# A change to a kernel

A Trainium2 kernel in Tile for eight cores. Each change is traced through the code before it is run; then its result is given, and at the end why.

## The inputs

From the reference program:

~~~python
kernel_name = 'mk_adaln_d1_jaxref_r4_eddf33'
~~~

The reference program's inputs, by name, type and shape, before any split over the cores:

~~~text
L0_attn_x: bfloat16 [16, 1024, 256]
L0_attn_q_w: bfloat16 [256, 256]
L0_attn_q_b: bfloat16 [256]
L0_attn_k_w: bfloat16 [256, 256]
L0_attn_k_b: bfloat16 [256]
L0_attn_v_w: bfloat16 [256, 256]
L0_attn_v_b: bfloat16 [256]
L0_attn_o_w: bfloat16 [256, 256]
L0_attn_o_b: bfloat16 [256]
L0_ffn_w_gate: bfloat16 [704, 256]
L0_ffn_w_up: bfloat16 [704, 256]
L0_ffn_w_down: bfloat16 [256, 704]
L0_c: bfloat16 [16, 256]
L0_wmod: bfloat16 [256, 1536]
~~~

## The kernel

This version passes the check below.

~~~python
import numpy as np
import concourse.bass as bass
import concourse.tile as tile
from concourse import mybir
from contextlib import ExitStack
F32 = mybir.dt.float32
BF = mybir.dt.bfloat16
F16 = mybir.dt.float16
I32 = mybir.dt.int32
I16 = mybir.dt.int16
ACT = mybir.ActivationFunctionType
OP = mybir.AluOpType
X = mybir.AxisListType.X
D, H, HD, S, I = 256, 16, 16, 1024, 704
CR = 63
def input_shard_spec():
    ax = ("core_a", "core_b", "hbm")
    return {
        "L0_attn_x": (ax, None, None),
        "L0_c": (ax, None),
        "L0_ffn_w_gate": (ax, None),
        "L0_ffn_w_up": (ax, None),
        "L0_ffn_w_down": (ax, None),
    }
def _consts(nc):
    slopes = np.array([(2.0 ** -0.5) * (2.0 ** -0.5) ** i for i in range(H)], np.float32)
    pos = np.arange(S, dtype=np.float32)
    ali = slopes[:, None] * pos[None, :]
    hi = ali.astype(np.float16)
    lo = (ali - hi.astype(np.float32)).astype(np.float16)
    kaug = np.zeros((2, 2, 16, 8, 512), np.float16)
    qaug = np.zeros((2, 16, 8, 512), np.float16)
    for h in range(H):
        for c in range(2):
            kaug[c, h % 2, 0, h // 2] = hi[h, 512 * c:512 * c + 512]
            kaug[c, h % 2, 1, h // 2] = lo[h, 512 * c:512 * c + 512]
            kaug[c, h % 2, 15, h // 2] = 1.0
        qaug[h % 2, 0, h // 2] = 1.0
        qaug[h % 2, 1, h // 2] = 1.0
    p = np.arange(64)[:, None]
    f = np.arange(128)[None, :]
    B = -60000.0
    msk = np.stack([np.where(f > p, B, 0.0), np.where(f > p + 64, B, 0.0),
                    np.where(p > f, B, 0.0), np.where(p + 64 > f, B, 0.0)], 1)
    msk = np.concatenate([msk, msk], 0).astype(np.float16)
    i64 = np.concatenate([np.eye(64), np.eye(64)], 0).astype(np.float16)
    c = {}
    c["kaug"] = nc.inline_tensor(kaug, name="c_kaug")
    c["qaug"] = nc.inline_tensor(qaug, name="c_qaug")
    c["msk"] = nc.inline_tensor(msk, name="c_msk")
    c["i64"] = nc.inline_tensor(i64, name="c_i64")
    c["id32"] = nc.inline_tensor(np.eye(128, dtype=np.float32), name="c_id32")
    c["id16"] = nc.inline_tensor(np.eye(128, dtype=np.float16), name="c_id16")
    c["nid16"] = nc.inline_tensor((-np.eye(128)).astype(np.float16), name="c_nid16")
    return c
class _Plan:
    def __init__(self):
        self.t = {"PE": 0.0, "ACT": 0.0, "DVE": 0.0, "POOL": 0.0}
        self.ready = {}
        self.last = {}
        self.cur = "main"
    def add(self, eng, cost, lat):
        same = self.last.get(self.cur) == eng and eng != "POOL"
        t0 = self.t[eng] if same else max(self.t[eng], self.ready.get(self.cur, 0.0))
        self.last[self.cur] = eng
        self.t[eng] = t0 + cost
        self.ready[self.cur] = t0 + cost + lat
def _n(ap):
    n = 1
    for d in ap.shape[1:]:
        n *= d
    return n
class _Eng:
    def __init__(self, eng, plan, key):
        self._e, self._p, self._k = eng, plan, key
    def __getattr__(self, name):
        f = getattr(self._e, name)
        if name in ("dma_start", "remote_dma_broadcast_einops"):
            return f
        p, k = self._p, self._k
        def call(*a, **kw):
            out = a[0]
            n = _n(out)
            if k == "PE":
                n = _n(kw["rhs"]) if "rhs" in kw else _n(out)
                half = kw.get("tile_position") is not None
                p.add(k, max(0.025, n * 0.0006) * (0.5 if half else 1.0), 0.15)
            elif k == "ACT":
                p.add(k, n * 0.000833 + 0.08, 0.15)
            elif k == "DVE":
                if name == "tensor_reduce":
                    c = _n(a[1]) * 0.00104 + 0.065
                elif name == "reciprocal":
                    c = n * 0.0083 + 0.06
                elif n < 100:
                    c = 0.07
                elif name == "tensor_scalar":
                    c = n * 0.0004 + 0.07
                elif out.dtype == F16:
                    c = n * 0.0007 + 0.06
                else:
                    c = n * 0.00104 + 0.07
                p.add(k, c, 0.08)
            else:
                c = n * 0.0011 + 0.25 if name == "tensor_scalar" else n * 0.0021 + 0.1
                p.add(k, c, 0.15)
            return f(*a, **kw)
        return call
def kernel(tc, ins, outs):
    nc = tc.nc
    plan = _Plan()
    V, G, A, PE = (_Eng(e, plan, k) for e, k in ((nc.vector, "DVE"), (nc.gpsimd, "POOL"), (nc.scalar, "ACT"), (nc.tensor, "PE")))
    SP = nc.sync
    consts = _consts(nc)
    x_in, c_in = ins["L0_attn_x"], ins["L0_c"]
    out = outs[0]
    with ExitStack() as es:
        cp = es.enter_context(tc.sbuf_pool(name="const", bufs=1))
        bp = es.enter_context(tc.sbuf_pool(name="batch", bufs=2))
        wp = es.enter_context(tc.sbuf_pool(name="work", bufs=2))
        pp = es.enter_context(tc.sbuf_pool(name="pexp", bufs=6))
        stp = es.enter_context(tc.psum_pool(name="st", bufs=3))
        op = es.enter_context(tc.psum_pool(name="acc", bufs=1))
        xp = es.enter_context(tc.psum_pool(name="mxp", bufs=2))
        mp = es.enter_context(tc.psum_pool(name="misc", bufs=2))
        def ps(shape, dt=F32):
            return mp.tile(shape, dt, name="mps", tag="mps")
        cs = cp.tile([2, D], BF, name="cs")
        SP.dma_start(cs[:], c_in[:, :])
        xs = []
        for b in range(2):
            xt = cp.tile([128, 8, D], BF, name=f"xt{b}")
            xs.append(xt)
        def load_x(b, q):
            SP.dma_start(xs[b][:, 4 * q:4 * q + 4, :], x_in[b, 512 * q:512 * q + 512, :].rearrange("(t p) f -> p t f", p=128))
        load_x(0, 0)
        wm = cp.tile([128, 2, 6 * D], BF, name="wm")
        A.dma_start(wm[:], ins["L0_wmod"].rearrange("(k p) f -> p k f", p=128))
        id32 = cp.tile([128, 128], F32, name="id32")
        id16 = cp.tile([128, 128], F16, name="id16")
        nid16 = cp.tile([128, 128], F16, name="nid16")
        msk = cp.tile([128, 4, 128], F16, name="msk")
        i64 = cp.tile([128, 64], F16, name="i64")
        A.dma_start(id32[:], consts["id32"][:, :])
        SP.dma_start(id16[:], consts["id16"][:, :])
        wns = {}
        for nm in ("k", "q", "v", "o"):
            wn = wp.tile([128, 2, D], BF, name="wn", bufs=2)
            (A if nm in "qk" else SP).dma_start(wn[:], ins[f"L0_attn_{nm}_w"].rearrange("(k p) f -> p k f", p=128))
            wns[nm] = wn
        bcol = cp.tile([128, 3, 2], BF, name="bcol")
        for i, nm in enumerate(("q", "k", "v")):
            SP.dma_start(bcol[:, i, :], ins[f"L0_attn_{nm}_b"].rearrange("(k p) -> p k", p=128))
        SP.dma_start(nid16[:], consts["nid16"][:, :])
        SP.dma_start(msk[:], consts["msk"][:, :, :])
        SP.dma_start(i64[:], consts["i64"][:, :])
        idb = cp.tile([128, 128], BF, name="idb")
        V.tensor_copy(idb[:], id16[:])
        zero = cp.tile([128, 136], F16, name="zero")
        V.memset(zero[:], 0.0)
        QA, KA, VA = {}, {}, {}
        def alloc_attn(b, c):
            qa = bp.tile([128, 8, 512], F16, name="QA", bufs=2)
            ka = bp.tile([128, 8, 512], F16, name="KA", bufs=3)
            va = bp.tile([128, 4, H, HD + 1], F16, name="VA", bufs=4)
            for j in range(2):
                SP.dma_start(qa[64 * j + 48:64 * j + 64, :, :], consts["qaug"][j, :, :, :])
                SP.dma_start(ka[64 * j + 48:64 * j + 64, :, :], consts["kaug"][c, j, :, :, :])
            G.memset(va[:, :, :, HD:HD + 1], 1.0)
            QA[b, c], KA[b, c], VA[b, c] = qa, ka, va
        ct = cp.tile([2, D], F32, name="ct")
        A.activation(ct[:], cs[:], ACT.Tanh, scale=0.5)
        V.scalar_tensor_tensor(ct[:], ct[:], 1.0, cs[:], op0=OP.add, op1=OP.mult)
        c2 = ct
        V.tensor_scalar(c2[:], ct[:], 128.0, None, op0=OP.mult)
        sT = cp.tile([128, 2, 2], F32, name="sT")
        p0 = ps([128, 2, 2])
        for k in range(2):
            PE.transpose(p0[:, k, :], c2[:, 128 * k:128 * k + 128], id32[0:2, 0:2])
        V.tensor_copy(sT[:], p0[:])
        sH = cp.tile([128, 2, 2], F16, name="sH")
        sL = cp.tile([128, 2, 2], F16, name="sL")
        V.tensor_copy(sH[:], sT[:])
        V.tensor_sub(sL[:], sT[:], sH[:])
        modT = cp.tile([128, 4, 2], F32, name="modT")
        for m in range(4):
            p0 = ps([128, 2])
            n = 0
            for k in range(2):
                for s_ in (sH, sL):
                    PE.matmul(p0[:], lhsT=wm[:, k, 128 * m:128 * m + 128], rhs=s_[:, k, :], start=n == 0, stop=n == 3)
                    n += 1
            V.tensor_scalar(modT[:, m, :], p0[:], 1.0 / 256, 1.0 if m >= 2 else 0.0, op0=OP.mult, op1=OP.add)
        ones = cp.tile([128, 128], F16, name="ones")
        V.memset(ones[:], 1.0)
        wT = {}
        def load_wT(nm):
            t = cp.tile([128, 2, D], BF, name=f"w{nm}T")
            p0 = ps([128, 2, D], BF)
            for k in range(2):
                for m in range(2):
                    PE.transpose(p0[:, k, 128 * m:128 * m + 128], wns[nm][:, m, 128 * k:128 * k + 128], idb[:])
            if nm == "q":
                A.activation(t[:], p0[:], ACT.Copy, scale=0.25)
            else:
                A.activation(t[:], p0[:], ACT.Copy)
            wT[nm] = t
        for nm in ("k", "q", "v"):
            load_wT(nm)
        bc32 = cp.tile([128, 3, 2], F32, name="bc32")
        V.tensor_copy(bc32[:], bcol[:])
        V.tensor_scalar(bc32[:, 0, :], bcol[:, 0, :], 0.25, None, op0=OP.mult)
        def ln_acc(mv, tiles, a, e):
            for i in range(a, e):
                st6 = wp.tile([128, 6], F32, name="st6", bufs=4)
                V.bn_stats(st6[:], tiles[i])
                V.bn_aggr(mv[:, i, :], st6[:])
        def ln_fin(mv, nt):
            v = wp.tile([128, 4], F32, name="lnv")
            y = wp.tile([128, 4], F32, name="lny")
            a = wp.tile([128, 4], F32, name="lna")
            nb = wp.tile([128, 4], F32, name="lnb")
            V.tensor_scalar(v[:, :nt], mv[:, :nt, 1], 1e-5, None, op0=OP.add)
            V.tensor_scalar(y[:, :nt].bitcast(I32), v[:, :nt].bitcast(I32), 1, None, op0=OP.logical_shift_right)
            V.tensor_scalar(y[:, :nt].bitcast(I32), y[:, :nt].bitcast(I32), -1.0, float(0x5F3759DF), op0=OP.mult, op1=OP.add)
            for _ in range(3):
                V.tensor_tensor(a[:, :nt], y[:, :nt], y[:, :nt], op=OP.mult)
                V.scalar_tensor_tensor(a[:, :nt], a[:, :nt], -0.5, v[:, :nt], op0=OP.mult, op1=OP.mult)
                V.scalar_tensor_tensor(y[:, :nt], a[:, :nt], 1.5, y[:, :nt], op0=OP.add, op1=OP.mult)
            V.scalar_tensor_tensor(nb[:, :nt], mv[:, :nt, 0], -1.0, y[:, :nt], op0=OP.mult, op1=OP.mult)
            return y, nb
        qk_ready = set()
        used = [0]
        pend1, pend2 = [], []
        freed = []
        def acq(k=0):
            while True:
                for t in [t for t in freed if t <= plan.t["PE"]]:
                    freed.remove(t)
                    used[0] -= 1
                if used[0] < (1 if pend1 else 2):
                    break
                yield
            used[0] += 1
        def rel(k=0):
            freed.append(plan.ready[plan.cur])
        def qkv(b, hf):
            sc = nc.dram_tensor(f"sc{b}{hf}", [2, 2, 256, 512], F16)
            tl = [xs[b][:, 4 * hf + t, :] for t in range(4)]
            mv = wp.tile([128, 4, 2], F32, name="mv", bufs=4)
            ln_acc(mv, tl, 0, 2)
            yield
            ln_acc(mv, tl, 2, 4)
            yield
            r, nb = ln_fin(mv, 4)
            hH = bp.tile([128, 2, 512], F16, name="hH")
            hL = bp.tile([128, 2, 512], F16, name="hL", bufs=1)
            nh = [wp.tile([128, 2, D], F32, name="hx", bufs=4) for _ in range(2)]
            for t in range(4):
                G.tensor_scalar(nh[t // 2][:, t % 2, :], tl[t], r[:, t:t + 1], nb[:, t:t + 1], op0=OP.mult, op1=OP.add)
            yield
            yield
            for k in range(2):
                yield from acq()
                p0 = ps([128, 512])
                for t in range(4):
                    PE.transpose(p0[:, 128 * t:128 * t + 128], nh[t // 2][:, t % 2, 128 * k:128 * k + 128], id32[:])
                yield
                h32 = wp.tile([128, 512], F32, name="h32")
                A.activation(hH[:, k, :], p0[:], ACT.Identity, bias=modT[:, k, b:b + 1], scale=modT[:, 2 + k, b:b + 1])
                A.activation(h32[:], p0[:], ACT.Identity, bias=modT[:, k, b:b + 1], scale=modT[:, 2 + k, b:b + 1])
                rel()
                G.tensor_sub(hL[:, k, :], h32[:], hH[:, k, :])
                yield
            alloc_attn(b, hf)
            for nm, dst, i in (("k", KA[b, hf], 1), ("q", QA[b, hf], 0)):
                for m in range(2):
                    hi = wp.tile([128, 512], F16, name="hi", bufs=3)
                    lo = wp.tile([128, 512], F16, name="lo", bufs=3)
                    yield from acq()
                    p0 = ps([128, 512])
                    nn = 0
                    for s_ in (hH, hL):
                        for k in range(2):
                            PE.matmul(p0[:], lhsT=wT[nm][:, k, 128 * m:128 * m + 128], rhs=s_[:, k, :], start=nn == 0, stop=nn == 3)
                            nn += 1
                    yield
                    bias = bc32[:, i, m:m + 1]
                    A.activation(hi[:], p0[:], ACT.Identity, bias=bias)
                    if (b, hf) == (0, 0):
                        V.scalar_tensor_tensor(lo[:], p0[:], bias, hi[:], op0=OP.add, op1=OP.subtract)
                    else:
                        f32 = wp.tile([128, 512], F32, name="h32")
                        A.activation(f32[:], p0[:], ACT.Identity, bias=bias)
                        G.tensor_sub(lo[:], f32[:], hi[:])
                    rel()
                    SP.dma_start(sc[i, 0, 128 * m:128 * m + 128, :], hi[:])
                    SP.dma_start(sc[i, 1, 128 * m:128 * m + 128, :], lo[:])
                    yield
                for s_, w in enumerate((0, 1, 0) if nm == "k" else (0, 0, 1)):
                    for j in range(2):
                        (A if (b, hf) == (0, 0) and j else SP).dma_start(dst[64 * j + 16 * s_:64 * j + 16 * s_ + 16, :, :],
                                     sc[i, w, :, :].rearrange("(g j d) c -> j d g c", j=2, d=16)[j])
            for t2 in range(2):
                yield from acq()
                p0 = ps([128, 2, D])
                for t in range(2):
                    for k in range(2):
                        o = 128 * (2 * t2 + t)
                        PE.matmul(p0[:, t, :], lhsT=hH[:, k, o:o + 128], rhs=wT["v"][:, k, :], start=k == 0, stop=k == 1)
                yield
                A.activation(VA[b, hf][:, 2 * t2:2 * t2 + 2, :, 0:HD], p0[:].rearrange("p t (h d) -> p t h d", d=HD), ACT.Copy)
                rel()
                yield
            qk_ready.add((b, hf))
        def max_ops(b, c, g):
            qa = QA[b, c]
            W = c + 1
            mx = wp.tile([128, 2, 4, W], F32, name=f"mx{c}", bufs=4)
            out_ = []
            def op(t, cc, j):
                nk = 512 if cc < c else 128 * (t + 1)
                last = cc == c
                px = xp.tile([128, 512], F32, name="xps")
                o = 64 * j
                PE.matmul(px[:, :nk], lhsT=qa[o:o + CR, g, 128 * t:128 * t + 128], rhs=KA[b, cc][o:o + CR, g, 0:nk],
                          start=True, stop=not last, tile_position=(o, 0), skip_group_check=True)
                if last:
                    for u in range(2):
                        PE.matmul(px[:, nk - 128 + 64 * u:nk - 64 + 64 * u], lhsT=msk[o:o + 64, 2 + u, :], rhs=i64[o:o + 64, :],
                                  start=False, stop=u == 1, tile_position=(o, 0), skip_group_check=True)
                V.tensor_reduce(mx[:, j, t, cc:cc + 1], px[:, :nk], axis=X, op=OP.max)
            def fin0():
                m16 = wp.tile([128, 8], F16, name="m16", bufs=6)
                if W == 1:
                    V.tensor_copy(m16[:], mx[:].rearrange("p j t w -> p (j t w)"))
                else:
                    V.tensor_tensor(m16[:].rearrange("p (j t) -> p j t", j=2), mx[:, :, :, 0], mx[:, :, :, 1], op=OP.max)
                return m16
            def fin1(m16):
                pT = ps([8, 128])
                PE.matmul(pT[:], lhsT=m16[:], rhs=nid16[:], start=True, stop=True)
                return pT
            def fin2(pT):
                mT = wp.tile([8, 128], F16, name="mT")
                V.tensor_copy(mT[:], pT[:])
                for j in range(2):
                    SP.dma_start(qa[64 * j + CR:64 * j + CR + 1, g, :], mT[4 * j:4 * j + 4, :])
            return [(op, t, cc, j) for t in range(4) for cc in range(W) for j in range(2)], fin0, fin1, fin2
        Os, Ps, Abs = {}, {}, {}
        def qk_exp(b, c, g, kt):
            qa = QA[b, c]
            q0 = max(0, 128 * kt - 512 * c)
            n = 512 - q0
            ka = KA[b, kt // 4]
            kc = 128 * (kt % 4)
            sts = [stp.tile([128, 512], F32, name="sps") for j in range(2)]
            PE.matmul(sts[0][:], lhsT=id16[:], rhs=msk[:].rearrange("p a b -> p (a b)"), start=True, stop=True, skip_group_check=True)
            for j in range(2):
                o = 64 * j
                PE.matmul(sts[j][:, :n], lhsT=ka[o:o + 64, g, kc:kc + 128], rhs=qa[o:o + 64, g, q0:512],
                          start=True, stop=kt < 4 * c, tile_position=(o, 0), skip_group_check=True)
            if kt >= 4 * c:
                for u in range(2):
                    for j in range(2):
                        o = 64 * j
                        PE.matmul(sts[j][:, 64 * u:64 * u + 64], lhsT=msk[o:o + 64, u, :], rhs=i64[o:o + 64, :], start=False,
                                  stop=u == 1, tile_position=(o, 0), skip_group_check=True)
            pj = []
            for j in range(2):
                P = pp.tile([128, 512], BF, name="P")
                A.activation(P[:, :n], sts[j][:, :n], ACT.Exp)
                pj.append(P)
            Ps[b, c, g, kt] = pj
        def pv(b, c, g, kt):
            q0 = max(0, 128 * kt - 512 * c)
            if kt == 0:
                O = op.tile([128, 4, 2, HD + 1], F32, name="O")
                Os[b, c, g] = O
                PE.matmul(O[:].rearrange("p a b c -> p (a b c)"), lhsT=zero[:, 0:128], rhs=zero[:, 0:136], start=True, stop=False, skip_group_check=True)
            O = Os[b, c, g]
            pj = Ps.pop((b, c, g, kt))
            for j in range(2):
                for qt in range(q0 // 128, 4):
                    off = 128 * qt - q0
                    PE.matmul(O[:, qt, j, :], lhsT=pj[j][:, off:off + 128], rhs=VA[b, kt // 4][:, kt % 4, 2 * g + j, :],
                              start=False, stop=kt == 4 * c + qt, skip_group_check=True)
            if kt == 4 * c + 3:
                Ab = Abs[b, c]
                R = wp.tile([128, 4, 2], F32, name="R")
                V.reciprocal(R[:], O[:, :, :, HD])
                V.tensor_tensor(Ab[:, :, 32 * g:32 * g + 32].rearrange("p t (j d) -> p t j d", j=2), O[:, :, :, 0:HD],
                                R[:].unsqueeze(3).broadcast_to([128, 4, 2, HD]), op=OP.mult)
        C22 = float(2 ** 22)
        def quant32(src, dst, P, nb):
            mx = wp.tile([128, 32], F32, name="qmx", bufs=4)
            rs = wp.tile([128, 32], F32, name="qrs", bufs=4)
            V.tensor_reduce(mx[:P, :nb], src, axis=X, op=OP.max, apply_absolute_value=True)
            yield
            V.tensor_scalar(mx[:P, :nb], mx[:P, :nb], (1.0 + 2.0 ** -22) / 6.0, 1e-12, op0=OP.mult, op1=OP.max)
            yield
            V.reciprocal(rs[:P, :nb], mx[:P, :nb])
            y = wp.tile([128, 32, 16], F32, name="qy", bufs=4)
            m = wp.tile([128, 32, 16], F32, name="qm", bufs=4)
            q = y
            G.tensor_tensor(y[:P, :nb], src, rs[:P, :nb].unsqueeze(2).broadcast_to([P, nb, 16]), op=OP.mult)
            yield
            yield
            V.tensor_scalar(m[:P, :nb].bitcast(I32), y[:P, :nb].bitcast(I32), 0x7F800000, None, op0=OP.bitwise_and)
            yield
            V.tensor_scalar(m[:P, :nb], m[:P, :nb], 1.0, 1.5 * C22, op0=OP.max, op1=OP.mult)
            G.tensor_tensor(y[:P, :nb], y[:P, :nb], m[:P, :nb], op=OP.add)
            G.tensor_tensor(q[:P, :nb], y[:P, :nb], m[:P, :nb], op=OP.subtract)
            G.tensor_tensor(dst, q[:P, :nb], mx[:P, :nb].unsqueeze(2).broadcast_to([P, nb, 16]), op=OP.mult)
            yield
            yield
            yield
        def quant16(src, dst, nb):
            mx = wp.tile([128, 44], F32, name="hmx", bufs=4)
            rs = wp.tile([128, 44], F32, name="hrs", bufs=4)
            V.tensor_reduce(mx[:, :nb], src, axis=X, op=OP.max, apply_absolute_value=True)
            yield
            V.tensor_scalar(mx[:, :nb], mx[:, :nb], 1.0 / 6.0, 1e-12, op0=OP.mult, op1=OP.max)
            yield
            V.reciprocal(rs[:, :nb], mx[:, :nb])
            y = wp.tile([128, 44, 16], F16, name="hy", bufs=4)
            m = wp.tile([128, 44, 16], F16, name="hm", bufs=4)
            G.tensor_tensor(y[:, :nb], src, rs[:, :nb].unsqueeze(2).broadcast_to([128, nb, 16]), op=OP.mult)
            yield
            yield
            V.tensor_scalar(m[:, :nb].bitcast(I16), y[:, :nb].bitcast(I16), 0x7C00, None, op0=OP.bitwise_and)
            yield
            V.tensor_scalar(m[:, :nb], m[:, :nb], 1.0, 768.0, op0=OP.max, op1=OP.mult)
            yield
            V.tensor_tensor(y[:, :nb], y[:, :nb], m[:, :nb], op=OP.add)
            yield
            V.tensor_tensor(y[:, :nb], y[:, :nb], m[:, :nb], op=OP.subtract)
            G.tensor_tensor(dst, y[:, :nb], mx[:, :nb].unsqueeze(2).broadcast_to([128, nb, 16]), op=OP.mult)
            yield
            yield
        NW = 2 * 88 * 2 + 6 * 32
        wall = cp.tile([128, 8, NW], F16, name="wall")
        def ffn_weights():
            wmine = cp.tile([128, NW], F16, name="wmine")
            G.memset(wmine[:], 0.0)
            for i, nm in enumerate(("gate", "up")):
                wn = wp.tile([88, D], BF, name="fwn")
                SP.dma_start(wn[:], ins[f"L0_ffn_w_{nm}"][:, :])
                wq = wp.tile([88, D], F16, name="fwq")
                yield from quant32(wn[:].rearrange("p (a e) -> p a e", e=16), wq[:].rearrange("p (a e) -> p a e", e=16), 88, 16)
                yield from acq()
                p0 = ps([128, 2, 88], F16)
                for k in range(2):
                    PE.transpose(p0[:, k, :], wq[:, 128 * k:128 * k + 128], id16[:88, :88])
                yield
                V.tensor_copy(wmine[:, 176 * i:176 * i + 176], p0[:].rearrange("p k n -> p (k n)"))
                rel()
                yield
            wn = wp.tile([32, I], BF, name="fwn2", bufs=1)
            SP.dma_start(wn[:], ins["L0_ffn_w_down"][:, :])
            wq = wp.tile([32, I], F16, name="fwq2", bufs=1)
            for u in range(2):
                sl = slice(352 * u, 352 * u + 352)
                yield from quant32(wn[:, sl].rearrange("p (a e) -> p a e", e=16), wq[:, sl].rearrange("p (a e) -> p a e", e=16), 32, 22)
            yield from acq()
            p0 = ps([128, 6, 32], F16)
            for k in range(6):
                P = 128 if k < 5 else 64
                PE.transpose(p0[:P, k, :], wq[:, 128 * k:128 * k + P], id16[:32, :32])
            yield
            V.tensor_copy(wmine[:, 352:352 + 160], p0[:, 0:5, :].rearrange("p k n -> p (k n)"))
            V.tensor_copy(wmine[:64, 512:544], p0[:64, 5, :])
            rel()
            yield
            stack = ExitStack()
            cc = stack.enter_context(tc.collective(replica_groups=[list(range(8))], shared_outs=[wall[:]], sems=1))
            (recv,) = cc.sems
            yield
            cc.remote_dma_broadcast_einops(wall[:], wmine[:], remote_sem=recv, repeat="R p f -> S p R f")
            for _ in range(12):
                yield
            cc.wait_inc(recv, 16, acquire=[wall[:]])
            stack.close()
            wall_ok[0] = True
            yield
        wall_ok = [False]
        def w_gu(i, k, q):
            return wall[:, 2 * q:2 * q + 2, 176 * i + 88 * k:176 * i + 88 * k + 88]
        rowmod, woG, boG = {}, [], []
        def rowmods():
            sHB = wp.tile([128, 2, 2, 128], F16, name="xq", bufs=4)
            sLB = wp.tile([128, 2, 2, 128], F16, name="xq", bufs=4)
            sH32 = cp.tile([128, 2, 2], F32, name="sH32")
            sL32 = cp.tile([128, 2, 2], F32, name="sL32")
            G.tensor_copy(sH32[:], sH[:])
            G.tensor_copy(sL32[:], sL[:])
            for k in range(2):
                for b in range(2):
                    G.tensor_scalar(sHB[:, k, b, :], ones[:], sH32[:, k, b:b + 1], None, op0=OP.mult)
                    G.tensor_scalar(sLB[:, k, b, :], ones[:], sL32[:, k, b:b + 1], None, op0=OP.mult)
            for b in range(2):
                for sec, nm in ((2, "ga"), (3, "sb"), (4, "cb"), (5, "gb")):
                    yield from acq()
                    p0 = ps([128, D])
                    n = 0
                    for k in range(2):
                        for s_ in (sHB, sLB):
                            PE.matmul(p0[:], lhsT=s_[:, k, b, :], rhs=wm[:, k, D * sec:D * sec + D], start=n == 0, stop=n == 3)
                            n += 1
                    yield
                    t = cp.tile([128, D], F32, name=f"{nm}{b}")
                    if nm == "sb":
                        A.activation(t[:], p0[:], ACT.Copy, scale=1.0 / 256)
                    elif nm == "cb":
                        A.activation(t[:], p0[:], ACT.Copy, scale=1.0 / 256, bias=1.0)
                    else:
                        sg = wp.tile([128, D], F32, name="y0", bufs=3)
                        mg = wp.tile([128, D], F32, name="y0", bufs=3)
                        A.activation(t[:], p0[:], ACT.Copy, scale=1.0 / 256)
                        V.tensor_scalar(sg[:], t[:], 0.0, 2.0, op0=OP.is_ge, op1=OP.mult)
                        V.scalar_tensor_tensor(mg[:], t[:], -1.0, t[:], op0=OP.mult, op1=OP.max)
                        V.tensor_scalar(mg[:], mg[:], 0.25, None, op0=OP.max)
                        V.scalar_tensor_tensor(t[:], sg[:], -1.0, mg[:], op0=OP.add, op1=OP.mult)
                    rowmod[nm, b] = t
                    rel()
                    yield
            yield from acq()
            load_wT("o")
            rel()
            obr = cp.tile([1, D], BF, name="obr")
            SP.dma_start(obr[:], ins["L0_attn_o_b"][:].unsqueeze(0))
            one1 = cp.tile([1, 128], BF, name="one1")
            V.memset(one1[:], 1.0)
            bvB = cp.tile([128, 2, 128], BF, name="bvB")
            for k in range(2):
                G.tensor_scalar(bvB[:, k, :], ones[:], bc32[:, 2, k:k + 1], None, op0=OP.mult)
            yield from acq()
            pbo = ps([128, D])
            PE.matmul(pbo[:], lhsT=one1[:], rhs=obr[:], start=True, stop=False)
            for k in range(2):
                PE.matmul(pbo[:], lhsT=bvB[:, k, :], rhs=wT["o"][:, k, :], start=False, stop=k == 1)
            for b in range(2):
                t = wp.tile([128, D], F32, name="y0", bufs=3)
                V.tensor_tensor(t[:], pbo[:], rowmod["ga", b][:], op=OP.mult)
                bh = cp.tile([1, D], F16, name=f"boH{b}")
                bl = cp.tile([1, D], F16, name=f"boL{b}")
                V.tensor_copy(bh[:], t[0:1, :])
                V.tensor_sub(bl[:], t[0:1, :], bh[:])
                hl = cp.tile([2, D], F16, name=f"boG{b}")
                SP.dma_start(hl[0:1, :], bh[:])
                SP.dma_start(hl[1:2, :], bl[:])
                boG.append(hl)
            rel()
            yield
            for b in range(2):
                wo = cp.tile([128, 2, D], F16, name=f"woG{b}")
                for k in range(2):
                    G.tensor_tensor(wo[:, k, :], wT["o"][:, k, :], rowmod["ga", b][:], op=OP.mult)
                woG.append(wo)
                yield
        def bcn(t, n):
            return t[:].unsqueeze(1).broadcast_to([128, n, D])
        def ffn(b, c, t0, n, pa=None, bk=0):
            pa = pa or ps
            Ab = Abs[b, c]
            x1 = bp.tile([128, 2, D], F32, name="x1", bufs=4)
            yield from acq(bk)
            pT = pa([128, 2, 2, 128], F16)
            for t in range(n):
                for k in range(2):
                    PE.transpose(pT[:, t, k, :], Ab[:, t0 + t, 128 * k:128 * k + 128], id16[:])
            yield
            aT = bp.tile([128, 2, 2, 128], F16, name="aT", bufs=3)
            A.activation(aT[:, :n], pT[:, :n], ACT.Copy)
            rel(bk)
            yield
            yield from acq(bk)
            p0 = pa([128, 2, D])
            for t in range(n):
                PE.matmul(p0[:, t, :], lhsT=idb[:], rhs=xs[b][:, 4 * c + t0 + t, :], start=True, stop=False)
                PE.matmul(p0[:, t, :], lhsT=ones[0:2, :], rhs=boG[b][:], start=False, stop=False)
                for k in range(2):
                    PE.matmul(p0[:, t, :], lhsT=aT[:, t, k, :], rhs=woG[b][:, k, :], start=False, stop=k == 1)
            yield
            A.activation(x1[:, :n, :], p0[:, :n, :], ACT.Copy)
            rel(bk)
            yield
            mv = wp.tile([128, 4, 2], F32, name="mv", bufs=4)
            ln_acc(mv, [x1[:, t, :] for t in range(n)], 0, n)
            yield
            r, nb = ln_fin(mv, n)
            h2 = wp.tile([128, 2, D], F32, name="hx", bufs=4)
            for t in range(n):
                G.tensor_scalar(h2[:, t, :], x1[:, t, :], r[:, t:t + 1], nb[:, t:t + 1], op0=OP.mult, op1=OP.add)
            G.tensor_tensor(h2[:, :n], h2[:, :n], bcn(rowmod["cb", b], n), op=OP.mult)
            G.tensor_tensor(h2[:, :n], h2[:, :n], bcn(rowmod["sb", b], n), op=OP.add)
            yield
            yield
            yield
            xq = wp.tile([128, 2, D], F16, name="xq", bufs=4)
            yield from quant32(h2[:, :n].rearrange("p t (a e) -> p (t a) e", e=16), xq[:, :n].rearrange("p t (a e) -> p (t a) e", e=16), 128, 16 * n)
            yield from acq(bk)
            pT = pa([128, 2, 2, 128], F16)
            for t in range(n):
                for k in range(2):
                    PE.transpose(pT[:, t, k, :], xq[:, t, 128 * k:128 * k + 128], id16[:])
            yield
            xT = bp.tile([128, 2, 2, 128], F16, name="xT", bufs=4)
            A.activation(xT[:, :n], pT[:, :n], ACT.Copy)
            rel(bk)
            yield
            ym = bp.tile([128, 2, D], BF, name="ym", bufs=4)
            yms[b, c, t0] = ym
            hhs = {}
            def gu(t):
                hh = wp.tile([128, I], F16, name="hh", bufs=4)
                hhs[t] = hh
                for q in range(4):
                    yield from acq(bk)
                    pg = pa([128, 2, 176])
                    for i in range(2):
                        for k in range(2):
                            PE.matmul(pg[:, i, :].rearrange("p (r n) -> p r n", r=2), lhsT=xT[:, t, k, :], rhs=w_gu(i, k, q), start=k == 0, stop=k == 1)
                    yield
                    th = wp.tile([128, 176], F32, name="th")
                    A.activation(th[:], pg[:, 0, :], ACT.Tanh, scale=0.5)
                    V.scalar_tensor_tensor(th[:], th[:], 1.0, pg[:, 0, :], op0=OP.add, op1=OP.mult)
                    V.tensor_tensor(hh[:, 176 * q:176 * q + 176], th[:], pg[:, 1, :], op=OP.mult)
                    rel(bk)
                    yield
            def rest(t):
                hq = hhs[t]
                yield from quant16(hhs[t][:].rearrange("p (a e) -> p a e", e=16), hq[:].rearrange("p (a e) -> p a e", e=16), 44)
                yield from acq(bk)
                pT2 = pa([128, 6, 128], F16)
                for k in range(6):
                    P = 128 if k < 5 else 64
                    PE.transpose(pT2[:P, k, :], hq[:, 128 * k:128 * k + P], id16[:])
                yield
                hT = wp.tile([128, 6, 128], F16, name="hT", bufs=4)
                A.activation(hT[:, 0:5, :], pT2[:, 0:5, :], ACT.Copy)
                A.activation(hT[:64, 5, :], pT2[:64, 5, :], ACT.Copy)
                rel(bk)
                yield
                yield from acq(bk)
                p0 = pa([128, D])
                for k in range(6):
                    P = 128 if k < 5 else 64
                    PE.matmul(p0[:].rearrange("p (r n) -> p r n", r=8), lhsT=hT[:P, k, :], rhs=wall[:P, :, 352 + 32 * k:384 + 32 * k], start=k == 0, stop=k == 5)
                yield
                y0 = wp.tile([128, D], F32, name="y0", bufs=3)
                A.activation(y0[:], p0[:], ACT.Copy, scale=0.5)
                rel(bk)
                G.tensor_tensor(y0[:], y0[:], rowmod["gb", b][:], op=OP.mult)
                G.tensor_tensor(ym[:, t, :], y0[:], x1[:, t, :], op=OP.add)
            yield from gu(0)
            if n == 1:
                yield from rest(0)
            else:
                a, e = gu(1), rest(0)
                while a or e:
                    if a and next(a, 1):
                        a = None
                    if e and next(e, 1):
                        e = None
                    yield
                yield from rest(1)
            ready.append((b, c, t0, n))
        yms, ready = {}, []
        def gathers():
            while True:
                if not ready:
                    yield
                    continue
                b, c, t0, ns = ready.pop(0)
                ym = yms[b, c, t0]
                every = nc.dram_tensor(f"ev{b}{c}{t0}", [8, 128, ns * D], BF)
                stack = ExitStack()
                cc = stack.enter_context(tc.collective(replica_groups=[list(range(8))], shared_outs=[every[:, :, :]], sems=1))
                (recv,) = cc.sems
                yield
                cc.remote_dma_broadcast_einops(every[:, :, :], ym[:, :ns, :].rearrange("p t f -> p (t f)"), remote_sem=recv, repeat="R p f -> S R p f")
                for _ in range(10 if not tail[0] else 0):
                    yield
                cc.wait_inc(recv, 16, acquire=[every[:, :, :]])
                stack.close()
                r0 = 512 * c + 128 * t0
                for r in range(8):
                    SP.dma_start(out[2 * r + b, r0:r0 + 128 * ns, :].rearrange("(t p) f -> p t f", p=128), every[r, :, :].rearrange("p (t f) -> p t f", f=D))
                yield
        tail = [False]
        def run(*gens):
            for g_ in gens:
                yield from g_
        def waitfor(cond):
            while not cond():
                yield
        def lazy(f, *a):
            yield from f(*a)
        steps = [(b, c, g, kt) for b in range(2) for c in range(2) for g in range(8) for kt in range(4 * c + 4)]
        first = {}
        for i, (b, c, g, kt) in enumerate(steps):
            if kt == 0:
                first[b, c, g] = i
        LAT = 14
        load_x(0, 1)
        plan.cur = "P"
        for _ in qkv(0, 0):
            plan.t["PE"] = max(plan.t.values()) + 0.1
        load_x(1, 0)
        load_x(1, 1)
        done_chunks = set()
        att = lambda b, c: (lambda: (b, c) in done_chunks)
        maxq = []
        groups = [(b, c, g) for b in range(2) for c in range(2) for g in range(8)]
        gi = [0]
        def pull_group():
            b, c, g = groups[gi[0]]
            gi[0] += 1
            ops, fin0, fin1, fin2 = max_ops(b, c, g)
            ln, S0 = 4 * c + 4, first[b, c, g]
            for k, o in enumerate(ops):
                maxq.append([S0 - LAT - ln + (k + 1) * ln / len(ops), o, (b, c, g, fin0, fin1, fin2) if k == len(ops) - 1 else None])
        crow = {}
        def max_fin(force=False):
            if pend2 and (force or plan.ready["fin"] <= plan.t["PE"]):
                plan.cur = "fin"
                key, f, pT = pend2.pop(0)
                f(pT)
                rel()
                crow[key] = plan.ready["fin"] + 2.9
                return True
            for t in [t for t in freed if t <= plan.t["PE"]]:
                freed.remove(t)
                used[0] -= 1
            if pend1 and not pend2 and used[0] < 2 and (force or pend1[0][3] <= plan.t["PE"]):
                key, f1, f2, _, m16 = pend1.pop(0)
                plan.cur = "fin"
                plan.ready["fin"] = 0.0
                used[0] += 1
                pend2.append((key, f2, f1(m16)))
                return True
            return False
        ring = [0.0, 0.0]
        def do_max(i, force=False):
            if not maxq:
                if gi[0] == len(groups) or groups[gi[0]][:2] not in qk_ready:
                    return False
                pull_group()
            if len(pend1) >= 3 or maxq[0][0] > i or not (force or ring[0] <= plan.t["PE"]):
                return False
            plan.cur = "mx"
            plan.ready["mx"] = ring.pop(0)
            _, (f, *arg), fin = maxq.pop(0)
            f(*arg)
            ring.append(plan.ready["mx"])
            if fin:
                m16 = fin[3]()
                pend1.append((fin[:3], fin[4], fin[5], plan.ready["mx"], m16))
            return True
        pro = run(rowmods(), ffn_weights(), qkv(0, 1))
        plan.cur = "P"
        while do_max(-10, True):
            while max_fin(True):
                pass
            plan.cur = "P"
            plan.t["PE"] = max(plan.t.values()) + 0.1
            for _ in range(2):
                next(pro, None)
        while max_fin(True) or pend1:
            plan.t["PE"] = max(plan.t.values()) + 0.1
        plan.cur = "P"
        for _ in pro:
            plan.t["PE"] = max(plan.t.values()) + 0.1
        t0_ = max(plan.t.values())
        for k in plan.t:
            plan.t[k] = t0_
        streams = {
            "Q": run(waitfor(att(0, 0)), lazy(qkv, 1, 0), waitfor(att(0, 1)), lazy(qkv, 1, 1)),
            "A": run(waitfor(att(0, 0)), lazy(ffn, 0, 0, 0, 2), waitfor(att(0, 1)),
                     lazy(ffn, 0, 1, 0, 2), waitfor(att(1, 0)), lazy(ffn, 1, 0, 0, 2)),
            "B": run(waitfor(att(0, 0)), lazy(ffn, 0, 0, 2, 2), waitfor(att(0, 1)),
                     lazy(ffn, 0, 1, 2, 2), waitfor(att(1, 0)), lazy(ffn, 1, 0, 2, 2)),
            "G": gathers(),
        }
        def idle():
            now = plan.t["PE"]
            plan.t["PE"] = min([t for t in [*plan.ready.values(), *freed] if t > now], default=now + 0.2)
        def pump(names):
            some = False
            for nm in names:
                if nm in streams and plan.ready.get(nm, 0) <= plan.t["PE"] + 0.05:
                    plan.cur = nm
                    before = dict(plan.t)
                    if next(streams[nm], 1) is not None:
                        del streams[nm]
                    some |= before != plan.t
            return some
        def fill(i, until, need):
            while plan.t["PE"] < until:
                order.reverse()
                if not (max_fin() or do_max(i) or pump(["Q"] + order)):
                    now = plan.t["PE"]
                    if now >= need:
                        break
                    plan.t["PE"] = min([t for t in [*plan.ready.values(), *freed, need] if t > now + 0.02], default=need)
        with tc.manual_schedule(engines={mybir.EngineType.PE, mybir.EngineType.Activation, mybir.EngineType.DVE, mybir.EngineType.Pool}):
            prev = None
            order = ["A", "B"]
            exps = [0.0] * 3
            for i, st_ in enumerate(steps):
                b, c, g, kt = st_
                if g == 0 and kt == 0:
                    Abs[b, c] = bp.tile([128, 4, D], F16, name="Ab")
                if kt == 0:
                    while (b, c, g) not in crow:
                        if not max_fin(True) and not do_max(i + 99, True):
                            if not pump(["Q", "A", "B"]):
                                idle()
                gate = max(exps[1], crow[b, c, g] if kt == 0 else 0.0)
                fill(i, gate, gate)
                key = f"s{i}"
                plan.cur = key
                plan.ready[key] = gate
                qk_exp(*st_)
                exps = [exps[2], plan.t["ACT"] - 0.45, plan.t["ACT"]]
                start = plan.t["PE"]
                next(streams["G"])
                need = plan.ready[pkey] if prev else 0.0
                fill(i, max(start + 1.4, need), need)
                if prev:
                    plan.cur = pkey
                    pv(*prev)
                    if prev[2:] == (7, 4 * prev[1] + 3):
                        done_chunks.add(prev[:2])
                prev, pkey = st_, key
            plan.cur = pkey
            pv(*prev)
            done_chunks.add((1, 1))
            tail[0] = True
            todo = [0, 1, 2, 3]
            while len(streams) > 1 or ready or todo:
                while todo and len(streams) < 5:
                    t = todo.pop(0)
                    streams[f"T{t}"] = ffn(1, 1, t, 1)
                names = [n_ for n_ in streams if n_ != "G"]
                if not pump(names):
                    idle()
                next(streams["G"])
            for k in range(3):
                next(streams["G"])
~~~

## The check

Each version is built for the chip and then run in the instruction-level simulator with its race detector on. The run must end, and the outputs must be finite and agree with the reference within bounds. A version can fail by a data race, a semaphore race, a deadlock, NaN or inf, wrong values, a read of memory that it has not written, or a refusal by the build. The simulator fills memory that was never written with NaN and refuses most reads of bytes that still belong to an earlier tile. Tile gives a tile its slot at its first write; tiles of one tag take their slots in the order in which the code first writes them, while other ready work may be reordered; a deadlock over slots is found when the kernel is built.

## Change 1, to the kernel above

~~~diff
--- before.py
+++ after.py
@@ -270,7 +270,7 @@
                 A.activation(hH[:, k, :], p0[:], ACT.Identity, bias=modT[:, k, b:b + 1], scale=modT[:, 2 + k, b:b + 1])
                 A.activation(h32[:], p0[:], ACT.Identity, bias=modT[:, k, b:b + 1], scale=modT[:, 2 + k, b:b + 1])
                 rel()
-                G.tensor_sub(hL[:, k, :], h32[:], hH[:, k, :])
+                (V if (b, hf) == (0, 0) else G).tensor_sub(hL[:, k, :], h32[:], hH[:, k, :])
                 yield
             alloc_attn(b, hf)
             for nm, dst, i in (("k", KA[b, hf], 1), ("q", QA[b, hf], 0)):
@@ -758,7 +758,7 @@
                 m16 = fin[3]()
                 pend1.append((fin[:3], fin[4], fin[5], plan.ready["mx"], m16))
             return True
-        pro = run(rowmods(), ffn_weights(), qkv(0, 1))
+        pro = iter(())
         plan.cur = "P"
         while do_max(-10, True):
             while max_fin(True):
@@ -776,10 +776,11 @@
         for k in plan.t:
             plan.t[k] = t0_
         streams = {
-            "Q": run(waitfor(att(0, 0)), lazy(qkv, 1, 0), waitfor(att(0, 1)), lazy(qkv, 1, 1)),
-            "A": run(waitfor(att(0, 0)), lazy(ffn, 0, 0, 0, 2), waitfor(att(0, 1)),
+            "R": run(rowmods(), ffn_weights()),
+            "Q": run(qkv(0, 1), waitfor(att(0, 0)), lazy(qkv, 1, 0), waitfor(att(0, 1)), lazy(qkv, 1, 1)),
+            "A": run(waitfor(lambda: (0, 0) in done_chunks and wall_ok[0] and len(woG) == 2), lazy(ffn, 0, 0, 0, 2), waitfor(att(0, 1)),
                      lazy(ffn, 0, 1, 0, 2), waitfor(att(1, 0)), lazy(ffn, 1, 0, 0, 2)),
-            "B": run(waitfor(att(0, 0)), lazy(ffn, 0, 0, 2, 2), waitfor(att(0, 1)),
+            "B": run(waitfor(lambda: (0, 0) in done_chunks and wall_ok[0] and len(woG) == 2), lazy(ffn, 0, 0, 2, 2), waitfor(att(0, 1)),
                      lazy(ffn, 0, 1, 2, 2), waitfor(att(1, 0)), lazy(ffn, 1, 0, 2, 2)),
             "G": gathers(),
         }
@@ -799,7 +800,7 @@
         def fill(i, until, need):
             while plan.t["PE"] < until:
                 order.reverse()
-                if not (max_fin() or do_max(i) or pump(["Q"] + order)):
+                if not (max_fin() or do_max(i) or pump(["Q", "R"] + order)):
                     now = plan.t["PE"]
                     if now >= need:
                         break
@@ -815,7 +816,7 @@
                 if kt == 0:
                     while (b, c, g) not in crow:
                         if not max_fin(True) and not do_max(i + 99, True):
-                            if not pump(["Q", "A", "B"]):
+                            if not pump(["Q", "R", "A", "B"]):
                                 idle()
                 gate = max(exps[1], crow[b, c, g] if kt == 0 else 0.0)
                 fill(i, gate, gate)
~~~

### Trace

1. The hunks in order.
 - `tensor_sub` into `hL` for (0,0) moves from GpSimd to VectorE. It touches `hL`, `h32`, `hH`, tags `hL` (bufs=1) and `h32` (bufs=2).
 - `pro` becomes `iter(())`, so `rowmods`, `ffn_weights` and `qkv(0, 1)` leave the prologue.
 - A new stream "R" runs `rowmods(), ffn_weights()`. "Q" begins with `qkv(0,1)`. "A" and "B" wait on `done_chunks`, `wall_ok` and `len(woG) == 2`. Tags touched include `mps`, `xq`, `y0`, `fwn`, `fwq`, `qmx/qrs/qy/qm`, and the `wall` collective.
 - `fill` and the `crow` loop pump "R" as well.

2. New operands of the VectorE subtract: output fp16 SBUF, inputs fp32 and fp16 SBUF, all starting at partition 0. The Trainium skill's page on the Vector engine warns about two SBUF inputs that start in different quadrants; both start in quadrant 0 here. `V.tensor_sub(sL[:], sT[:], sH[:])` has the same fp32/fp16 operand mix. The subtract runs in fp32 and rounds to fp16. The readers are the later PE matmuls on `hL`, which depend on the tile whichever engine wrote it. Closed.

3. Prologue with an empty `pro`. `next(pro, None)` returns None and `for _ in pro` runs zero times. The thresholds are `S0 - LAT - ln + (k+1)*ln/8`. Group (0,0,0) runs from -17.5 to -14, and group (0,0,1) with S0=4 from -13.5 to -10; both satisfy `<= -10`. Group (0,0,2) starts at -9.5 and stops the loop. So `crow` gets two keys. Only (0,0) needs to be in `qk_ready`, and `for _ in qkv(0, 0)` adds it. If `used` is still 2, `max_fin(True)` returns False, but `while max_fin(True) or pend1` advances the planned PE time until the freed entry expires. Closed.

4. Does any max or attention step for (0,1) read `QA[0,1]` or `KA[0,1]` before they exist? `do_max` refuses through `groups[gi[0]][:2] not in qk_ready`. Step 32 is the first of (0,1), and `while (b, c, g) not in crow` pumps "Q" and "R" or calls `idle()` until the group is finished. `qk_ready.add((b, hf))` is the last line of `qkv`, after the VA writes. `qk_exp` and `pv` therefore come after those writes in the code. Closed.

5. PSUM tag `mps`, 2 slots, under a fixed engine order. The danger is a third tile whose first write precedes, on an in-order engine, the last reader of an older one. Every holder in R calls `yield from acq()` first: eight row modulations, `load_wT("o")`, `pbo`, two weight transposes, one down transpose. Each calls `rel()` after its last reader. Q holds one tile at a time, and `fin1` takes one only if `used[0] < 2`. With R holding 1 and Q holding 1, `used` is 2 and `fin1` waits. R and Q hold no tile while asking for another, so each can reach its `rel()`. When `pend1` is non-empty, `acq` demands `used < 1`, which lets `fin1` through. No cycle over these slots.

6. `rel` reads `plan.ready[plan.cur]`. For "R", is that key present? `pump` sets `plan.cur = nm`, and `G.tensor_copy(sH32[:], sH[:])` calls `add` before the first `rel`. No KeyError. `pump` deletes a finished stream, and later names are guarded by `if nm in streams`.

7. SBUF tags shared by R and others.
 - `xq` (4): `sHB` and `sLB` occupy two through the row modulations; `ffn` tiles come only after the gate.
 - `y0` (3): `sg` and `mg` are written and read without a yield between; two live.
 - `qmx`, `qrs`, `qy`, `qm` (4): one `quant32` of R at a time, and A and B have not started.
 - `fwn`, `fwq` (2), `fwn2`, `fwq2` (1): one each per pass.
 - `wn` (2): the "o" tile takes its slot after k and q were transposed in the prologue, and is read by `load_wT("o")`.
 - `mv`, `hx`: Q alone until A and B start; then Q 2 + A 1 + B 1 = 4 of `hx`.
 - `hL` (1): `qkv(0,1)` writes after the PE reads of `qkv(0,0)`, which precede it in the code.
 No live count exceeds its slots.

8. Do later buffers depend on A and B starting in time? `Ab` has bufs=2. `Abs[1,0]` is first written in `pv` at (1,0,0,3), step 99, and needs every read of `Abs[0,0]` by `ffn(0,0,0,2)` and `ffn(0,0,2,2)` to have finished. A late gate could put those transposes after that write and produce a slot cycle. R's planned length: GpSimd scalars 8 x 0.39 = 3.1 us; `woG` 4 x 0.64 = 2.6 us; `quant32` on GpSimd about 2.6 us twice and 3.4 us twice; eight modulations of roughly 1.5 us; with latencies about 30 to 45 us. Steps are paced by `start + 1.4`, so 32 steps of (0,0) are about 45 us and 64 steps of (0,1) a further 90 us. The `ffn` reads of `Ab` are its first instructions. The gate should open near the end of (0,0) or early in (0,1), tens of microseconds before step 99. This is an estimate, but with a large margin.

9. The same for `Abs[1,1]`, first written after step 128: it needs the first reads of `ffn(0,1,...)`, which follow the end of `ffn(0,0,...)`. `ffn(0,0)` has most of (0,1) plus all of (1,0), a planned 130 us or so. The added delay is the rest of R only. No cycle is visible, though the planner's exact times cannot be formed by hand.

10. Starvation of R: `fill` calls `pump` only if `max_fin` and `do_max` did nothing. `do_max` is bounded by `maxq[0][0] > i` and by the two-entry `ring`, and in (0,0) there are only 8 max ops per 4 steps. R advances once per `pump` if `plan.ready["R"]` has passed. Its empty yields cost iterations.

11. First reads of what R makes. `ffn` reads `boG`, `woG`, `rowmod` and `wall`. `len(woG) == 2` holds only after both `woG` and both `boG` tiles were appended, and all `rowmod` keys precede them. `wall_ok[0] = True` follows `cc.wait_inc(recv, 16, acquire=[wall[:]])`, so `w_gu` reads come after the acquire in the code. The tail's `ffn(1,1,t,1)` has no gate of its own; it starts after step 191, when A and B have passed theirs by step 8. Closed.

12. The collective now sits inside the manual schedule. `ffn_weights` enters `tc.collective`, yields, broadcasts, yields 12 times, waits for 16, closes. `gathers` opens its own only when `ready` is non-empty, which needs a complete `ffn` and hence `wall_ok`. So the two never overlap, and each collective has one sender set and one wait. All eight cores trace the same order. `wmine` is memset and copied before the broadcast reads it. How the builder places `wait_inc` is not printed.

13. Values: no formula changes; only the engine of one subtract and the position of instructions. Space: no new tags or sizes.

14. Weighing: no certain fault was found. The riskiest new access is the read of `wall` in `w_gu` after a collective moved into the streams, closed by `wall_ok[0]` in the gates of A and B. The remaining risk is a slot cycle on `Ab` if R were slow, which step 8 makes unlikely. The forecast is a pass.

Verdict before the run: it passes the check (chance of passing: 82 in 100).

### Result

The version deadlocked.

~~~text
concourse.bass_interp.DeadlockException: Deadlock detected!
Tile mps_7876 (needed by I-7877, InstMatmult from kernel.py::107) is waiting for a slot of tag 'mps' (without tag= or offset=, a tile's tag is its name) of pool 'misc' (bufs=2); all of that tag's slots are held by mps_7855, mps_7865.
Tile hh_7796 (needed by I-7864, InstTensorTensor from kernel.py::107) is waiting for a slot of tag 'hh' (without tag= or offset=, a tile's tag is its name) of pool 'work' (bufs=4); all of that tag's slots are held by hh_7621, hh_7731, hh_7767, hh_7828.
If the tiles on a line above must be live at the same time, raise bufs= for their tag or give some of them another tag.
Core 0, ins I-7870, InstReciprocal from kernel.py::107 deadlocked waiting for instruction I-7864, InstTensorTensor from kernel.py::107 to start in instruction I-7870
Core 0, ins I-7873, InstTensorTensor from kernel.py::107 deadlocked waiting for instruction I-7870, InstReciprocal from kernel.py::107 to complete in instruction I-7873
Core 0, ins I-7881, InstReciprocal from kernel.py::107 deadlocked waiti
~~~

## Trying a fix

The message says hh_7796, first written by I-7864, finds all 4 `hh` slots held by hh_7621, hh_7731, hh_7767, hh_7828; I-7870 queues behind it, and mps_7876 waits for mps_7855 and mps_7865. The rest is cut. In a two-tile `ffn`, `gu(1)` runs beside `rest(0)`, so "A" and "B" hold up to 2 `hh` each: 4 in all. Five live tiles need a third `ffn`, which only the tail supplies: `len(streams) < 5` lets T0 and T1 join A, B and G, needing up to 6. Gating A and B on the new stream R likely kept them inside `ffn(1, 0, ...)` at the tail. The repair must bound simultaneous `hh` tiles by 4; counting A and B double at admission does so without space, whereas `bufs=6` costs SBUF.

~~~diff
--- before.py
+++ after.py
@@ -842,5 +842,5 @@
             todo = [0, 1, 2, 3]
             while len(streams) > 1 or ready or todo:
-                while todo and len(streams) < 5:
+                while todo and len(streams) + ("A" in streams) + ("B" in streams) < 5:
                     t = todo.pop(0)
                     streams[f"T{t}"] = ffn(1, 1, t, 1)
~~~

With A, B and G the sum is 5, so no tail stream starts. With one of A and B left it is 3, so two start: 2 + 1 + 1 `hh` tiles. With G alone four start: 4 tiles. G always counts one, so the bound holds, and later finishes admit the rest. No space is added. Remaining risk: four tail streams starting together press on `aT` with 3 slots, or a later fault was hidden. A pass is likely. Chance of passing: 82 in 100.

The patched version passed the check.

The run confirms that counting A and B double at admission closes the deadlock, with no second fault behind it; the patched version was not run on a chip. That A and B were still in `ffn(1, 0, ...)` stays likely, not shown. The patch cures the fault. It gives up tail streams while both A and B live, and one of three while only one of them does: the old bound let A or B alone be joined by three, which is 2 + 3 = 5 `hh` tiles, so both need not have been live. Four tail streams still share three `aT` slots by timing alone.

## Why change 1 failed

The rule, from the message and Tile's slots in a fixed engine order: when the written order keeps more tiles of a tag live at once than it has slots, the next first write waits for a slot, and it deadlocks if the accesses that would free the slot, or work they depend on, stand behind that write in an engine's order. Here the VectorE steps of `quant16` on older `hh` tiles can stand behind the waiting VectorE write. The kernel before the change has the same tail; nothing in its code bounded `hh` to 4, and likely only timing, with A and B further along when the tail began, protected it.

On a chip. The build stops while the instructions are being ordered, so no program exists and nothing reaches a chip.

The trace in hindsight. Step 7 closed with "No live count exceeds its slots" after counting tags that R or Q uses, which does not hold for the tags that only `ffn` uses: it never visited `hh = wp.tile([128, I], F16, name="hh", bufs=4)`. Step 11 noted that A and B had passed their gates by the tail and stopped there; whether they had finished was not asked. Step 9 dismissed the delay as "the rest of R only" without following it to `len(streams) < 5`.

Step 8 also misread the pacing. `start + 1.4` is no floor: `fill` leaves by `if now >= need: break` when nothing can run, so steps can be shorter and attention can end earlier relative to A and B. Its estimates of 45 and 90 us, and step 9's 130 us, therefore are not lower bounds. Step 14 ranked `Ab` as the remaining slot risk; the message names `hh` and `mps` instead. The `mps` line is likely a consequence: slots released by VectorE reads stay held while VectorE waits for an `hh` slot.

To carry over. When a change delays streams in a hand-ordered Tile schedule, recount the live tiles of every tag those streams use at the point where later streams join them, and check that something in the code, not just timing, keeps the count within `bufs`, or else that nothing needed to free a slot stands behind the write that waits for it.
